# A change to a kernel

A Trainium2 kernel in Tile for eight cores. Each change is traced through the code before it is run; then its result is given, and at the end why.

## The inputs

From the reference program:

~~~python
kernel_name = 'mk_flamingo_gated_d1_seqx_r4_d19e44'
~~~

The reference program's inputs, by name, type and shape, before any split over the cores:

~~~text
x: bfloat16 [4, 512, 256]
ctx_768: bfloat16 [4, 1024, 192]
g_xattn: bfloat16 [1]
g_ffn: bfloat16 [1]
L0_xattn_Wq: bfloat16 [256, 256]
L0_xattn_bq: bfloat16 [256]
L0_xattn_Wk: bfloat16 [192, 256]
L0_xattn_bk: bfloat16 [256]
L0_xattn_Wv: bfloat16 [192, 256]
L0_xattn_bv: bfloat16 [256]
L0_xattn_Wo: bfloat16 [256, 256]
L0_xattn_bo: bfloat16 [256]
L0_ffn_norm_weight: bfloat16 [256]
L0_ffn_router_w: bfloat16 [8, 256]
L0_ffn_sw1: bfloat16 [256, 1024]
L0_ffn_sb1: bfloat16 [1024]
L0_ffn_sw2: bfloat16 [1024, 256]
L0_ffn_sb2: bfloat16 [256]
L0_ffn_ew1: bfloat16 [8, 256, 1024]
L0_ffn_eb1: bfloat16 [8, 1024]
L0_ffn_ew2: bfloat16 [8, 1024, 256]
L0_ffn_eb2: bfloat16 [8, 256]
~~~

## The kernel

This version passes the check below.

~~~python
import itertools
import concourse.bass as bass
import concourse.tile as tile
from concourse import mybir
from concourse.masks import make_identity
BF = mybir.dt.bfloat16
F32 = mybir.dt.float32
I32 = mybir.dt.int32
U32 = mybir.dt.uint32
ACT = mybir.ActivationFunctionType
ALU = mybir.AluOpType
X = mybir.AxisListType.X
SCORE_LIMIT = 64.0
WHY = "the values are counts of at most 256 selected slots"
def input_shard_spec():
    return {
        "x": (("core_a", "core_b"), "hbm", None),
        "ctx_768": (("core_a", "core_b"), None, None),
    }
def kernel(tc, ins, outs):
    nc = tc.nc
    P = 128
    PE, AC, DV, PL = (mybir.EngineType.PE, mybir.EngineType.Activation, mybir.EngineType.DVE,
                      mybir.EngineType.Pool)
    V, A, G, T = nc.vector, nc.scalar, nc.gpsimd, nc.tensor
    with (
        tc.sbuf_pool(name="const", bufs=1) as cp,
        tc.sbuf_pool(name="wts", bufs=1) as wp,
        tc.sbuf_pool(name="work", bufs=1) as sb,
        tc.sbuf_pool(name="pp", bufs=6) as pp,
        tc.sbuf_pool(name="rot", bufs=3) as rot,
        tc.sbuf_pool(name="sl", bufs=1) as sl,
        tc.psum_pool(name="ps_s", bufs=2) as ps_s,
        tc.psum_pool(name="ps_o", bufs=1) as ps_o,
        tc.psum_pool(name="ps_h", bufs=2) as ps_h,
        tc.psum_pool(name="ps_m", bufs=1) as ps_m,
        tc.block(schedule_with_timeline_sim=True),
    ):
        x_sb = sb.tile([P, 2, 256], BF, name="x_sb")
        nc.sync.dma_start(out=x_sb[:], in_=ins["x"][0].rearrange("(t p) d -> p t d", p=P))
        ctx_sb = sb.tile([P, 8, 192], BF, name="ctx_sb")
        for n in range(2):
            nc.sync.dma_start(out=ctx_sb[:, 4 * n:4 * n + 4, :],
                              in_=ins["ctx_768"][0].rearrange("(p j) d -> p j d", j=8)[:, 4 * n:4 * n + 4, :])
        wk = cp.tile([96, 2, 256], BF, name="wk")
        nc.sync.dma_start(out=wk[:], in_=ins["L0_xattn_Wk"][:].rearrange("(k p) n -> p k n", p=96))
        brow0 = cp.tile([4, P], BF, name="brow0")
        nc.sync.dma_start(out=brow0[0:2, :], in_=ins["L0_xattn_bq"][:].rearrange("(r c) -> r c", c=P))
        nc.sync.dma_start(out=brow0[2:4, :], in_=ins["L0_xattn_bk"][:].rearrange("(r c) -> r c", c=P))
        wq = cp.tile([P, 2, 256], BF, name="wq")
        nc.sync.dma_start(out=wq[:], in_=ins["L0_xattn_Wq"][:].rearrange("(k p) n -> p k n", p=P))
        wv = cp.tile([96, 2, 256], BF, name="wv")
        nc.sync.dma_start(out=wv[:], in_=ins["L0_xattn_Wv"][:].rearrange("(k p) n -> p k n", p=96))
        gb = cp.tile([P, 2], BF, name="gb")
        nc.sync.dma_start(out=gb[:, 0:1], in_=ins["g_xattn"][:].partition_broadcast(P))
        nc.sync.dma_start(out=gb[:, 1:2], in_=ins["g_ffn"][:].partition_broadcast(P))
        brow = cp.tile([P, P], BF, name="brow")
        NB_SB1, NB_EB2, NB_BO, NB_BV, NB_SB2, NB_NW = 64, 72, 88, 90, 92, 94
        wo = cp.tile([P, 2, 280], BF, name="wo")
        rw8 = cp.tile([8, 256], BF, name="rw8")
        eb8 = cp.tile([8, 256], BF, name="eb8")
        nc.sync.dma_start(out=brow[NB_BO:NB_BO + 2, :], in_=ins["L0_xattn_bo"][:].rearrange("(r c) -> r c", c=P))
        nc.sync.dma_start(out=brow[NB_BV:NB_BV + 2, :], in_=ins["L0_xattn_bv"][:].rearrange("(r c) -> r c", c=P))
        nc.sync.dma_start(out=brow[NB_SB2:NB_SB2 + 2, :], in_=ins["L0_ffn_sb2"][:].rearrange("(r c) -> r c", c=P))
        nc.sync.dma_start(out=brow[NB_NW:NB_NW + 2, :],
                          in_=ins["L0_ffn_norm_weight"][:].rearrange("(r c) -> r c", c=P))
        nc.sync.dma_start(out=brow[0:64, :], in_=ins["L0_ffn_eb1"][:].rearrange("e (r c) -> (e r) c", c=P))
        nc.sync.dma_start(out=brow[64:72, :], in_=ins["L0_ffn_sb1"][:].rearrange("(r c) -> r c", c=P))
        nc.sync.dma_start(out=brow[72:88, :], in_=ins["L0_ffn_eb2"][:].rearrange("e (r c) -> (e r) c", c=P))
        nc.sync.dma_start(out=rw8[:], in_=ins["L0_ffn_router_w"][:, :])
        nc.sync.dma_start(out=eb8[:], in_=ins["L0_ffn_eb2"][:, :])
        nc.sync.dma_start(out=wo[:, :, 0:256], in_=ins["L0_xattn_Wo"][:].rearrange("(k p) n -> p k n", p=P))
        w1 = [wp.tile([P, 2, 1024], BF, name=f"w1_{e}") for e in range(9)]
        w2 = [wp.tile([P, 8, 256], BF, name=f"w2_{e}") for e in range(9)]
        nc.sync.dma_start(out=w1[8][:], in_=ins["L0_ffn_sw1"][:].rearrange("(k p) n -> p k n", p=P))
        nc.sync.dma_start(out=w2[8][:], in_=ins["L0_ffn_sw2"][:].rearrange("(k p) n -> p k n", p=P))
        for e in range(8):
            nc.sync.dma_start(out=w1[e][:], in_=ins["L0_ffn_ew1"][e].rearrange("(k p) n -> p k n", p=P))
            nc.sync.dma_start(out=w2[e][:], in_=ins["L0_ffn_ew2"][e].rearrange("(k p) n -> p k n", p=P))
        man0 = tc.manual_schedule(engines={PE, DV, PL})
        man0.__enter__()
        warm = sb.tile([P, 1], F32, name="warm")
        wz = cp.tile([P, 256], BF, name="wz")
        V.memset(wz[:], 0.0)
        V.memset(warm[:], 0.0)
        A.activation(warm[:], warm[:], ACT.Exp)
        V.memset(brow[96:P, :], 0.0)
        zl = cp.tile([P, 280], BF, name="zl")
        V.memset(zl[:], 0.0)
        mhalf = cp.tile([P, 1], F32, name="mhalf")
        G.memset(mhalf[:], -0.5)
        ident = cp.tile([P, P], BF, name="ident")
        make_identity(nc, ident[:])
        hm = cp.tile([P, 8], F32, name="hm")
        G.memset(hm[:], 1.0)
        G.affine_select(out=hm[:], in_=hm[:], compare_op=ALU.is_ge, fill=0.0, base=0,
                        pattern=[[-16, 8]], channel_multiplier=1)
        G.affine_select(out=hm[:], in_=hm[:], compare_op=ALU.is_ge, fill=0.0, base=15,
                        pattern=[[16, 8]], channel_multiplier=-1)
        iota8 = cp.tile([P, 8], F32, name="iota8")
        G.iota(iota8[:], pattern=[[1, 8]], base=0, channel_multiplier=0, allow_small_or_imprecise_dtypes=True)
        va = sb.tile([P, 8, 16, 17], BF, name="va")
        G.memset(va[:, :, :, 16:17], 1.0)
        wu_ps = ps_s.tile([P, 1024], F32, tag="S", name="wu_ps")
        for i in range(12):
            T.matmul(wu_ps[:, 0:256], lhsT=wz[:, 0:P], rhs=wz[:], start=True, stop=True)
        st = sb.tile([P, 2, 6], F32, name="st")
        mv = sb.tile([P, 2, 2], F32, name="mv")
        rstd = sb.tile([P, 2], F32, name="rstd")
        xh = sb.tile([P, 2, 256], BF, name="xh")
        def ln_stats(t):
            V.bn_stats(out=st[:, t, :], in_=x_sb[:, t, :])
            V.bn_aggr(out=mv[:, t, :], in_=st[:, t, :])
            V.tensor_scalar_add(out=rstd[:, t:t + 1], in0=mv[:, t, 1:2], scalar1=1e-5)
            G.tensor_tensor(out=rstd[:, t:t + 1], in0=rstd[:, t:t + 1], in1=mhalf[:], op=ALU.pow)
        def x_hat(t):
            V.tensor_scalar(out=xh[:, t, :], in0=x_sb[:, t, :], scalar1=mv[:, t, 0:1], scalar2=rstd[:, t:t + 1],
                            op0=ALU.subtract, op1=ALU.mult)
        ln_stats(0)
        x_hat(0)
        cT = sb.tile([96, 2, 1024], BF, name="cT")
        def c_tr(n, k):
            c_ps = (ps_h, ps_s)[n].tile([96, 512], BF, tag="hS"[n], name="c_ps")
            for j in range(4):
                T.transpose(c_ps[:, j * P:(j + 1) * P], ctx_sb[:, n * 4 + j, k * 96:(k + 1) * 96], ident[:])
            return c_ps
        def c_out(n, k, c_ps):
            (A.copy, V.tensor_copy)[k](out=cT[:, k, n * 512:(n + 1) * 512], in_=c_ps[:])
        kT = sb.tile([P, 2, 1024], BF, name="kT")
        qT = sb.tile([P, 2, 256], BF, name="qT")
        qz = sb.tile([P, 2, 16, P], BF, name="qz")
        bt = cp.tile([P, 4], F32, name="bt")
        def k_half(m, n, eng):
            k_ps = ps_h.tile([P, 512], F32, tag="h", name="k_ps")
            for k in range(2):
                T.matmul(k_ps[:], lhsT=wk[:, k, m * P:(m + 1) * P], rhs=cT[:, k, n * 512:(n + 1) * 512],
                         start=(k == 0), stop=(k == 1))
            if eng is A:
                A.activation(kT[:, m, n * 512:(n + 1) * 512], k_ps[:], ACT.Identity, bias=bt[:, 2 + m:3 + m])
            else:
                V.tensor_scalar_add(out=kT[:, m, n * 512:(n + 1) * 512], in0=k_ps[:], scalar1=bt[:, 2 + m:3 + m])
        xT = sb.tile([P, 2, 2, P], BF, name="xT")
        def x_tr(t):
            xT_ps = ps_m.tile([P, 2, P], BF, tag="m", name="xT_ps")
            for k in range(2):
                T.transpose(xT_ps[:, k, :], xh[:, t, k * P:(k + 1) * P], ident[:])
            V.tensor_copy(out=xT[:, t, :, :], in_=xT_ps[:])
        def q_proj(t, m):
            q_ps = ps_m.tile([P, P], F32, tag="m", name="q_ps")
            for k in range(2):
                T.matmul(q_ps[:], lhsT=wq[:, k, m * P:(m + 1) * P], rhs=xT[:, t, k, :], start=(k == 0), stop=(k == 1))
            V.tensor_scalar_add(out=qT[:, m, t * P:(t + 1) * P], in0=q_ps[:], scalar1=bt[:, m:m + 1])
        last_mask = [None]
        def q_mask(t, h, eng):
            last_mask[0] = eng.tensor_scalar_mul(out=qz[:, t, h, :], in0=qT[:, h // 8, t * P:(t + 1) * P],
                                  scalar1=hm[:, h % 8:h % 8 + 1])
        first_v = None
        def v_proj(g):
            nonlocal first_v
            pool, tag = ((ps_o, "o"), (ps_m, "m"), (ps_h, "h"), (ps_h, "h"))[g]
            v_ps = pool.tile([P, 2, 256], F32, tag=tag, name="v_ps")
            for j in range(2):
                for k in range(2):
                    T.matmul(v_ps[:, j, :], lhsT=cT[:, k, (g * 2 + j) * P:(g * 2 + j + 1) * P], rhs=wv[:, k, :],
                             start=(k == 0), stop=(k == 1))
            first_v = V.tensor_copy(out=va[:, g * 2:g * 2 + 2, :, 0:16],
                                    in_=v_ps[:].rearrange("p j (h d) -> p j h d", d=16))
        c00 = c_tr(0, 0)
        c_out(0, 0, c00)
        c01 = c_tr(0, 1)
        c_out(0, 1, c01)
        c10 = c_tr(1, 0)
        c_out(1, 0, c10)
        x_tr(0)
        c11 = c_tr(1, 1)
        bt_ps = ps_o.tile([P, 4], BF, tag="o", name="bt_ps")
        T.transpose(bt_ps[:], brow0[:], ident[0:4, 0:4])
        c_out(1, 1, c11)
        V.tensor_copy(out=bt[:], in_=bt_ps[:])
        k_half(0, 0, A)
        q_proj(0, 0)
        q_mask(0, 0, V)
        q_mask(0, 1, V)
        k_half(0, 1, A)
        v_proj(0)
        iota_c = cp.tile([P, 256], BF, name="iota_c")
        G.iota(iota_c[:], pattern=[[1, 256]], base=0, channel_multiplier=0, allow_small_or_imprecise_dtypes=True)
        iota_b = cp.tile([P, P], BF, name="iota_b")
        G.iota(iota_b[:], pattern=[[1, P]], base=1, channel_multiplier=0, allow_small_or_imprecise_dtypes=True)
        tri = cp.tile([P, P], BF, name="tri")
        G.memset(tri[:], 1.0)
        G.affine_select(out=tri[:], in_=tri[:], compare_op=ALU.is_ge, fill=0.0, base=-1,
                        pattern=[[1, P]], channel_multiplier=-1)
        ones = cp.tile([P, P], BF, name="ones")
        last_const = G.memset(ones[:], 1.0)
        o_tiles = {}
        first_exp = []
        last_s = [None]
        def scores(t, h):
            m = h // 8
            s_ps = ps_s.tile([P, 8, P], F32, tag="S", name="s_ps")
            for j in range(8):
                last_s[0] = T.matmul(s_ps[:, j, :], lhsT=kT[:, m, j * P:(j + 1) * P], rhs=qz[:, t, h, :], start=True, stop=True)
            p_sb = pp.tile([P, 8, P], BF, tag="p", name="p_sb")
            first_exp.append(A.activation(p_sb[:], s_ps[:], ACT.Exp, scale=0.25))
            return p_sb
        zeroth = [scores(0, 0), scores(0, 1)]
        s_mark = last_s[0]
        v_proj(1)
        ln_stats(1)
        man0.__exit__(None, None, None)
        q_mask(0, 2, V)
        for h in range(3, 8):
            q_mask(0, h, G)
        def av(t, h, p_sb):
            if h == 0:
                o_tiles[t] = (ps_o, ps_m)[t].tile([P, 280], F32, tag="om"[t], name="o_ps")
                T.matmul(o_tiles[t][:, 0:272], lhsT=zl[:, 0:P], rhs=zl[:, 0:272], start=True, stop=False,
                         skip_group_check=True)
            for j in range(8):
                T.matmul(o_tiles[t][:, h * 17:(h + 1) * 17], lhsT=p_sb[:, j, :], rhs=va[:, j, h, :], start=False,
                         stop=(h == 15 and j == 7), skip_group_check=True)
        at = sb.tile([P, 2, 256], BF, name="at")
        rl = sb.tile([P, 2, 16], F32, name="rl")
        aT = sb.tile([P, 2, 2, P], BF, name="aT")
        def norm_heads(t, half):
            ov = o_tiles[t][:, 0:272].rearrange("p (h d) -> p h d", d=17)[:, half * 8:half * 8 + 8, :]
            V.reciprocal(out=rl[:, t, half * 8:half * 8 + 8], in_=ov[:, :, 16])
            V.tensor_mul(out=at[:, t, half * P:(half + 1) * P].rearrange("p (h d) -> p h d", d=16),
                         in0=ov[:, :, 0:16],
                         in1=rl[:, t, half * 8:half * 8 + 8].unsqueeze(2).to_broadcast([P, 8, 16]))
        def select(t, half):
            V.copy_predicated(out=at[:, t, half * P:(half + 1) * P], mask=slow[:].to_broadcast([P, P]),
                              data=slow_at[:, t, half * P:(half + 1) * P])
        def attention(t, hooks, ps):
            done = 0
            for h in range(16):
                for f in hooks.get(h, ()):
                    f()
                if h + 2 < 16:
                    ps.append(scores(t, h + 2))
                with tc.issue_after(last_s[0].ins):
                    while done < h - (1 if h < 8 else 0):
                        av(t, done, ps[done])
                        done += 1
            av(t, 15, ps[15])
        def rest_q():
            k_half(1, 0, V)
            q_proj(0, 1)
            for h in range(8, 16):
                q_mask(0, h, G)
            yield
            k_half(1, 1, V)
            x_hat(1)
            yield
            x_tr(1)
            yield
            for m in range(2):
                q_proj(1, m)
            for h in range(16):
                q_mask(1, h, G)
        tg = cp.tile([P, 2], F32, name="tg")
        btf = cp.tile([P, 72], F32, name="btf")
        colb = cp.tile([P, 4], BF, name="colb")
        nwb = cp.tile([P, 2, 256], F32, name="nwb")
        rwf = cp.tile([8, 256], F32, name="rwf")
        r3 = cp.tile([8, 3, 256], BF, name="r3")
        rw3 = cp.tile([P, 2, 24], BF, name="rw3")
        woT = cp.tile([P, 2, 256], BF, name="woT")
        wrf = cp.tile([P, 2, 8], F32, name="wrf")
        xb = sb.tile([P, 2, 256], F32, name="xb")
        lb = sb.tile([P, 8], F32, name="lb")
        xrT = sb.tile([P, 2, 256], BF, name="xrT")
        lx = sb.tile([P, 3, 8], F32, name="lx")
        def weight_work():
            with tc.issue_after(first_exp[0].ins):
                A.activation(tg[:], gb[:], ACT.Exp, scale=2.0)
            V.tensor_scalar_add(out=tg[:], in0=tg[:], scalar1=1.0)
            V.reciprocal(out=tg[:], in_=tg[:])
            V.tensor_scalar(out=tg[:], in0=tg[:], scalar1=-2.0, scalar2=1.0, op0=ALU.mult, op1=ALU.add)
            xr_ps = ps_h.tile([P, 2, 2, P], BF, tag="h", name="xr_ps")
            for t in range(2):
                for k in range(2):
                    T.transpose(xr_ps[:, k, t, :], x_sb[:, t, k * P:(k + 1) * P], ident[:])
            V.tensor_copy(out=xrT[:], in_=xr_ps[:].rearrange("p k t c -> p k (t c)"))
            yield
            bc_ps = ps_h.tile([P, P], BF, tag="h", name="bc_ps")
            T.transpose(bc_ps[:], brow[:], ident[:])
            V.tensor_copy(out=btf[:], in_=bc_ps[:, 0:72])
            V.tensor_copy(out=colb[:], in_=bc_ps[:, NB_BO:NB_BO + 4])
            nw_ps = ps_h.tile([P, 4, P], F32, tag="h", name="nw_ps")
            for i, r in enumerate((NB_NW, NB_NW + 1, NB_SB2, NB_SB2 + 1)):
                T.matmul(nw_ps[:, i, :], lhsT=ident[:, r:r + 1].to_broadcast([P, P]), rhs=brow[:], start=True, stop=True)
            V.tensor_copy(out=nwb[:], in_=nw_ps[:].rearrange("p (a b) c -> p a (b c)", a=2))
            yield
            V.tensor_mul(out=rwf[:], in0=rw8[:], in1=nwb[0:8, 0, :])
            for i in range(3):
                V.tensor_copy(out=r3[:, i, :], in_=rwf[:])
                if i < 2:
                    V.tensor_sub(out=rwf[:], in0=rwf[:], in1=r3[:, i, :])
            r3_ps = ps_h.tile([P, 2, 3, 8], BF, tag="h", name="r3_ps")
            for k in range(2):
                for i in range(3):
                    T.transpose(r3_ps[:, k, i, :], r3[:, i, k * P:(k + 1) * P], ident[0:8, 0:8])
            V.tensor_copy(out=rw3[:], in_=r3_ps[:].rearrange("p k i e -> p k (i e)"))
            yield
            lx_ps = ps_h.tile([P, 3, 24], F32, tag="h", name="lx_ps")
            for i in range(3):
                for k in range(2):
                    T.matmul(lx_ps[:, i, :], lhsT=(xrT[:, k, i * P:(i + 1) * P] if i < 2 else ones[:]), rhs=rw3[:, k, :],
                             start=(k == 0), stop=(k == 1))
            V.reduce_sum(out=lx[:], in_=lx_ps[:].rearrange("p a (i e) -> p a e i", i=3), axis=X)
            wT_ps = ps_h.tile([P, 2, 2, P], BF, tag="h", name="wT_ps")
            for o in range(2):
                for k in range(2):
                    T.transpose(wT_ps[:, o, k, :], wo[:, k, o * P:(o + 1) * P], ident[:])
            V.tensor_copy(out=woT[:], in_=wT_ps[:].rearrange("p o k c -> p o (k c)"))
            yield
            wr_ps = ps_h.tile([P, 2, 24], F32, tag="h", name="wr_ps")
            for k in range(2):
                for o in range(2):
                    T.matmul(wr_ps[:, k, :], lhsT=woT[:, o, k * P:(k + 1) * P], rhs=rw3[:, o, :], start=(o == 0),
                             stop=(o == 1))
            V.reduce_sum(out=wrf[:], in_=wr_ps[:].rearrange("p k (i e) -> p k e i", i=3), axis=X)
            for i in range(3):
                V.tensor_copy(out=wo[:, :, 256 + 8 * i:264 + 8 * i], in_=wrf[:])
                if i < 2:
                    V.tensor_sub(out=wrf[:], in0=wrf[:], in1=wo[:, :, 256 + 8 * i:264 + 8 * i])
        def weight_late():
            be_ps = ps_h.tile([P, 280], F32, tag="h", name="be_ps")
            for k in range(2):
                T.matmul(be_ps[:], lhsT=colb[:, 2 + k:3 + k].to_broadcast([P, P]), rhs=wo[:, k, :], start=(k == 0), stop=False,
                         skip_group_check=True)
            for k in range(2):
                T.matmul(be_ps[:, 256:280], lhsT=colb[:, k:k + 1].to_broadcast([P, P]), rhs=rw3[:, k, :], start=False, stop=False,
                         skip_group_check=True)
                T.matmul(be_ps[:, k * P:(k + 1) * P], lhsT=ident[:, NB_BO + k:NB_BO + k + 1].to_broadcast([P, P]),
                         rhs=brow[:], start=False, stop=(k == 1), skip_group_check=True)
            for t in range(2):
                V.scalar_tensor_tensor(out=xb[:, t, :], in0=be_ps[:, 0:256], scalar=tg[:, 0:1], in1=x_sb[:, t, :],
                                       op0=ALU.mult, op1=ALU.add)
            V.reduce_sum(out=lb[:], in_=be_ps[:, 256:280].rearrange("p (i e) -> p e i", i=3), axis=X)
            for t in range(2):
                V.scalar_tensor_tensor(out=lx[:, t, :], in0=lb[:], scalar=tg[:, 0:1], in1=lx[:, t, :],
                                       op0=ALU.mult, op1=ALU.add)
        slow = sb.tile([P, 1], I32, name="slow")
        slow_at = sb.tile([P, 2, 256], BF, name="slow_at")
        slow_v = []
        def guard():
            blk = cp.tile([P, 8, 16], BF, name="blk")
            with tc.issue_after(first_v.ins):
                V.tensor_copy(out=blk[:], in_=hm[:].unsqueeze(2).to_broadcast([P, 8, 16]))
            am = sb.tile([P, 2, 2], F32, name="am")
            V.tensor_reduce(out=am[:, 0, :], in_=kT[:], axis=X, op=ALU.max, apply_absolute_value=True)
            V.tensor_reduce(out=am[:, 1, :], in_=qT[:], axis=X, op=ALU.max, apply_absolute_value=True)
            ab = sb.tile([P, 2], BF, name="ab")
            V.tensor_mul(out=ab[:], in0=am[:, 0, :], in1=am[:, 1, :])
            bd_ps = ps_m.tile([P, 2], F32, tag="m", name="bd_ps")
            T.matmul(bd_ps[:], lhsT=blk[:].rearrange("p a b -> p (a b)"), rhs=ab[:], start=True, stop=True)
            yield
            ok = sb.tile([P, 2], BF, name="ok")
            V.tensor_scalar(out=ok[:], in0=bd_ps[:], scalar1=0.25, scalar2=SCORE_LIMIT, op0=ALU.mult, op1=ALU.is_le)
            ok_ps = ps_m.tile([P, 1], F32, tag="m", name="ok_ps")
            for m in range(2):
                T.matmul(ok_ps[:], lhsT=ones[:], rhs=ok[:, m:m + 1], start=(m == 0), stop=(m == 1))
            V.tensor_scalar(out=slow[:], in0=ok_ps[:], scalar1=255.5, scalar2=None, op0=ALU.is_lt)
            yield
            _, val = nc.values_load_multi_w_load_instructions(
                slow[0:1, 0:1], min_val=0, max_val=1, skip_runtime_bounds_check_because="the value is a comparison's result")
            slow_v.append(val[0])
        rq, ww, gd = rest_q(), weight_work(), guard()
        def step(g):
            def go():
                with tc.issue_after(last_s[0].ins):
                    next(g, None)
            return go
        def v_late(g):
            with tc.issue_after(s_mark.ins):
                v_proj(g)
        attention(0, {0: [lambda: v_late(2)], 1: [lambda: v_late(3)], 2: [step(rq)], 3: [step(rq)], 4: [step(rq)],
                      5: [step(rq), step(ww)], 6: [step(ww)], 7: [step(ww)], 8: [step(gd)], 9: [step(ww)],
                      10: [step(gd)], 11: [step(ww)], 12: [step(gd)]}, zeroth)
        for g in (rq, ww, gd):
            assert next(g, g) is g
        x2 = sb.tile([P, 2, 256], F32, name="x2")
        xc = sb.tile([P, 2, 256], F32, name="xc")
        nb = sb.tile([P, 2, 256], BF, name="nb")
        nT = sb.tile([P, 2, 2, P], BF, name="nT")
        mm = sb.tile([P, 2, 2, 8], BF, name="mm")
        gm = sb.tile([P, 2, 2, 8], BF, name="gm")
        ci = sb.tile([P, 2, 2, 8], I32, name="ci")
        pk = sb.tile([P, 2, 8], F32, name="pk")
        pos = sb.tile([P, 2, 2], F32, name="pos")
        w12 = sb.tile([P, 2, 2], F32, name="w12")
        def sm(shape, dt, name, t):
            return sb.tile(shape, dt, name=f"{name}{t}")
        nb_op = {}
        def post(t, pool, tag, mpool, mtag):
            if t == 0:
                a_ps = pool.tile([P, P], BF, tag=tag, name="a_ps")
                T.transpose(a_ps[:], at[:, t, P:256], ident[:])
                V.tensor_copy(out=aT[:, t, 1, :], in_=a_ps[:])
            else:
                norm_heads(1, 1)
                select(1, 1)
                a_ps = pool.tile([P, 2, P], BF, tag=tag, name="a_ps")
                for k in range(2):
                    T.transpose(a_ps[:, k, :], at[:, t, k * P:(k + 1) * P], ident[:])
                V.tensor_copy(out=aT[:, t, :, :], in_=a_ps[:])
            yield
            y_ps = mpool.tile([P, 280], F32, tag=mtag, name="y_ps")
            for k in range(2):
                T.matmul(y_ps[:], lhsT=aT[:, t, k, :], rhs=wo[:, k, :], start=(k == 0), stop=(k == 1))
            V.scalar_tensor_tensor(out=x2[:, t, :], in0=y_ps[:, 0:256], scalar=tg[:, 0:1], in1=xb[:, t, :],
                                   op0=ALU.mult, op1=ALU.add)
            st2 = sm([P, 6], F32, "st2", t)
            mv2 = sm([P, 2], F32, "mv2", t)
            lg = sm([P, 8], F32, "lg", t)
            V.bn_stats(out=st2[:], in_=x2[:, t, :])
            V.reduce_sum(out=lg[:], in_=y_ps[:, 256:280].rearrange("p (i e) -> p e i", i=3), axis=X)
            V.bn_aggr(out=mv2[:], in_=st2[:])
            V.scalar_tensor_tensor(out=lg[:], in0=lg[:], scalar=tg[:, 0:1], in1=lx[:, t, :], op0=ALU.mult, op1=ALU.add)
            V.scalar_tensor_tensor(out=lg[:], in0=lx[:, 2, :], scalar=mv2[:, 0:1], in1=lg[:], op0=ALU.mult,
                                   op1=ALU.subtract, reverse1=True)
            u2 = sm([P, 1], F32, "u2", t)
            r2 = sm([P, 1], F32, "r2", t)
            V.tensor_scalar(out=u2[:], in0=mv2[:, 1:2], scalar1=1e-5, scalar2=1e-8, op0=ALU.add, op1=ALU.mult)
            mx = sm([P, 8], F32, "mx", t)
            ix = sm([P, 8], U32, "ix", t)
            V.max(out=mx[:], in_=lg[:])
            V.tensor_add(out=u2[:], in0=u2[:], in1=mv2[:, 1:2])
            G.tensor_tensor(out=r2[:], in0=u2[:], in1=mhalf[:], op=ALU.pow)
            V.max_index(out=ix[:], in_max=mx[:], in_values=lg[:])
            i8 = iota8[:].unsqueeze(1).to_broadcast([P, 2, 8])
            ib = ix[:, 0:2].unsqueeze(2).to_broadcast([P, 2, 8])
            V.tensor_tensor(out=mm[:, t, :, :], in0=i8, in1=ib, op=ALU.is_equal)
            V.tensor_tensor(out=gm[:, t, :, :], in0=i8, in1=ib, op=ALU.is_gt)
            mk = sm([P, 8], F32, "mk", t)
            mko = V.tensor_add(out=mk[:], in0=mm[:, t, 0, :], in1=mm[:, t, 1, :])
            with tc.issue_after(mko.ins):
                V.scalar_tensor_tensor(out=xc[:, t, :], in0=x2[:, t, :], scalar=mv2[:, 0:1], in1=nwb[:, 0, :],
                                       op0=ALU.subtract, op1=ALU.mult)
            yield
            r_ps = pool.tile([P, 3, 8], F32, tag=tag, name="r_ps")
            for i, (l, r) in enumerate(((ones, mm), (tri, mm), (ones, gm))):
                for k in range(2):
                    T.matmul(r_ps[:, i, :], lhsT=l[:], rhs=r[:, t, k, :], start=(k == 0), stop=(k == 1))
            V.tensor_scalar_max(out=ci[0:1, t, 0, :], in0=r_ps[0:1, 0, :], scalar1=1.0)
            V.scalar_tensor_tensor(out=pk[:, t, :], in0=r_ps[:, 1, :], scalar=1.0, in1=mk[:], op0=ALU.add, op1=ALU.mult)
            V.tensor_copy(out=ci[0:1, t, 1, :], in_=r_ps[0:1, 2, :])
            rk = sm([P, 3, 8], F32, "rk", t)
            V.tensor_copy(out=rk[:], in_=r_ps[:])
            nb_op[t] = V.tensor_scalar_mul(out=nb[:, t, :], in0=xc[:, t, :], scalar1=r2[:])
            yield
            n_ps = pool.tile([P, 2, P], BF, tag=tag, name="n_ps")
            for k in range(2):
                T.transpose(n_ps[:, k, :], nb[:, t, k * P:(k + 1) * P], ident[:])
            if t == 1:
                A.copy(out=nT[:, t, :, :], in_=n_ps[:])
            else:
                V.tensor_copy(out=nT[:, t, :, :], in_=n_ps[:])
            tmp = sm([P, 2, 8], F32, "tmp", t)
            V.tensor_add(out=rk[:, 0, :], in0=rk[:, 1, :], in1=rk[:, 2, :])
            V.tensor_mul(out=tmp[:], in0=mm[:, t, :, :], in1=rk[:, 0, :].unsqueeze(1).to_broadcast([P, 2, 8]))
            V.reduce_sum(out=pos[:, t, :], in_=tmp[:], axis=X)
            w = w12[:, t, :]
            nr = sm([P, 1], F32, "nr", t)
            V.tensor_scalar_mul(out=nr[:], in0=r2[:], scalar1=-1.0)
            A.activation(w, mx[:, 0:2], ACT.Exp, scale=nr[:])
        x2b = sb.tile([P, 2, 256], F32, name="x2b")
        mine = [sb.tile([P, 256], BF, name=f"mine{t}") for t in range(2)]
        every = [sb.tile([P, 8, 256], BF, name=f"every{t}") for t in range(2)]
        Ge = sb.tile([P, 2, 8, P], BF, name="Ge")
        Xe = sb.tile([P, 2, 8, 2, P], BF, name="Xe")
        eoS = [sb.tile([P, 8, 2, P], BF, name=f"eoS{t}") for t in range(2)]
        with tc.issue_after(last_mask[0].ins):
            G.memset(slow_at[:], 0.0)
        for t in range(2):
            with tc.issue_after(last_mask[0].ins):
                G.memset(eoS[t][:], 0.0)
        eoT = [sb.tile([P, 2, 384], BF, name=f"eoT{t}") for t in range(2)]
        GT = sb.tile([P, 2, 2, P], BF, name="GT")
        wdT = sb.tile([8, 2, P], BF, name="wdT")
        eo = sb.tile([P, 2, 2, 256], BF, name="eo")
        hS = sb.tile([P, 2, 8, P], BF, name="hS")
        def shared_l1(t, g, ev):
            h_ps = ps_h.tile([P, 4, P], F32, tag="h", name="h_ps")
            for jj in range(4):
                j = g * 4 + jj
                for k in range(2):
                    T.matmul(h_ps[:, jj, :], lhsT=w1[8][:, k, j * P:(j + 1) * P], rhs=nT[:, t, k, :],
                             start=(k == 0), stop=(k == 1))
            for jj in range(4):
                j = g * 4 + jj
                b = btf[:, NB_SB1 + j:NB_SB1 + j + 1]
                if ev is A:
                    A.activation(hS[:, t, j, :], h_ps[:, jj, :], ACT.Relu, bias=b)
                else:
                    V.tensor_scalar(out=hS[:, t, j, :], in0=h_ps[:, jj, :], scalar1=b, scalar2=0.0, op0=ALU.add,
                                    op1=ALU.max)
        def shared_l2(t):
            y_ps = bank([P, 256], "ysh_ps")
            for j in range(8):
                T.matmul(y_ps[:], lhsT=hS[:, t, j, :], rhs=w2[8][:, j, :], start=(j == 0), stop=(j == 7))
            with tc.issue_after(relu_op[0].ins):
                V.scalar_tensor_tensor(out=x2b[:, t, :], in0=nwb[:, 1, :], scalar=tg[:, 1:2], in1=x2[:, t, :],
                                       op0=ALU.mult, op1=ALU.add)
            V.scalar_tensor_tensor(out=x2b[:, t, :], in0=y_ps[:], scalar=tg[:, 1:2], in1=x2b[:, t, :],
                                   op0=ALU.mult, op1=ALU.add)
        def gather(t, evs, e2s=range(4)):
            for e2 in e2s:
                x_ps = ps_h.tile([P, 2, 2, P], F32, tag="h", name="x_ps")
                for i in range(2):
                    e = 2 * e2 + i
                    V.tensor_scalar(out=Ge[:, t, e, :], in0=iota_b[:], scalar1=pk[:, t, e:e + 1], scalar2=None,
                                    op0=ALU.is_equal)
                    for k in range(2):
                        T.matmul(x_ps[:, i, k, :], lhsT=nb[:, t, k * P:(k + 1) * P], rhs=Ge[:, t, e, :], start=True,
                                 stop=True)
                if evs[e2 % 2] is A:
                    A.copy(out=Xe[:, t, 2 * e2:2 * e2 + 2, :, :], in_=x_ps[:])
                else:
                    V.tensor_copy(out=Xe[:, t, 2 * e2:2 * e2 + 2, :, :], in_=x_ps[:])
        regs = {}
        def load_counts(t):
            _, cnt = nc.values_load_multi_w_load_instructions(
                ci[0:1, t, 0, :], engines=[PE, DV, AC], min_val=1, max_val=P,
                skip_runtime_bounds_check_because=WHY)
            _, offs = nc.values_load_multi_w_load_instructions(
                ci[0:1, t, 1, :], engines=[PL], min_val=0, max_val=256,
                skip_runtime_bounds_check_because=WHY)
            if t == 1:
                _, last = nc.values_load_multi_w_load_instructions(
                    ci[0:1, t, 1, 6:8], engines=[DV], min_val=0, max_val=256,
                    skip_runtime_bounds_check_because=WHY)
                offs = offs[:6] + last
            r = {"off": offs}
            for name, eng, base, step in (("pe_r", T, 0, []), ("pe_b", T, 8, None), ("dv_2", V, 0, [(P, 2)]),
                                          ("dv_4", V, 8, [(P, 4)]), ("ac_4", A, 0, [(P, 4)]) if t == 0 else ("ac_1", A, 0, [])):
                r[name] = [eng.shape_register(16 * t + base + e) for e in range(8)]
                for g in range(2):
                    es = range(4 * g, 4 * g + 4)
                    eng.move_shape([r[name][e] for e in es],
                                   [[(0, cnt[e])] if step is None else [(1, cnt[e])] + step for e in es])
            if t == 1:
                r["ac_4"] = {7: A.shape_register(8)}
                A.move_shape([r["ac_4"][7]], [[(1, cnt[7]), (P, 4)]])
            regs[t] = r
        def bias_dyn(t, out, r, e):
            T.matmul(out.shape_from_register(regs[t]["pe_r"][e]), lhsT=brow[:],
                     rhs=ident[:, r:r + 1].to_broadcast([P, P]).shape_from_register(regs[t]["pe_b"][e]),
                     start=True, stop=False)
        hid = {}
        banks = itertools.cycle(((ps_m, "m"), (ps_o, "o")))
        def bank(shape, name):
            pool, tag = next(banks)
            return pool.tile(shape, F32, tag=tag, name=name)
        relu_op = [None]
        def expert_l1(t, e, ev, col=False):
            r = regs[t]
            n = r["pe_r"][e]
            h = hid[t, e] = rot.tile([P, 8, P], BF, tag=f"hR{t}", name="hR")
            h_ps = ps_s.tile([P, 8, P], F32, tag="S", name="h_ps")
            for j in range(8):
                if j >= 4 or not col:
                    bias_dyn(t, h_ps[:, j, :], e * 8 + j, e)
                for k in range(2):
                    T.matmul(h_ps[:, j, :].shape_from_register(n), lhsT=w1[e][:, k, j * P:(j + 1) * P],
                             rhs=Xe[:, t, e, k, :].shape_from_register(n), start=(j < 4 and col and k == 0), stop=(k == 1))
            if ev is not A:
                relu_op[0] = V.tensor_scalar_max(out=h[:, 4:8, :].shape_from_register(r["dv_4"][e]),
                                    in0=h_ps[:, 4:8, :].shape_from_register(r["dv_4"][e]), scalar1=0.0)
            if not col:
                A.activation(h[:, 0:4, :].shape_from_register(r["ac_4"][e]),
                             h_ps[:, 0:4, :].shape_from_register(r["ac_4"][e]), ACT.Relu)
            for j in range(4 if col else 0):
                A.activation(h[:, j, :].shape_from_register(r["ac_1"][e]),
                             h_ps[:, j, :].shape_from_register(r["ac_1"][e]), ACT.Relu,
                             bias=btf[:, e * 8 + j:e * 8 + j + 1])
            if ev is A:
                A.activation(h[:, 4:8, :].shape_from_register(r["ac_4"][e]),
                             h_ps[:, 4:8, :].shape_from_register(r["ac_4"][e]), ACT.Relu)
        def expert_l2(t, e, copy):
            r = regs[t]
            n = r["pe_r"][e]
            h = hid[t, e]
            eo_ps = bank([P, 2, P], "eo_ps")
            for oh in range(2):
                for j in range(8):
                    T.matmul(eo_ps[:, oh, :].shape_from_register(n), lhsT=w2[e][:, j, oh * P:(oh + 1) * P],
                             rhs=h[:, j, :].shape_from_register(n), start=(j == 0), stop=(j == 7))
            V.tensor_copy(out=eoS[t][:, e, :, :].shape_from_register(r["dv_2"][e]),
                          in_=eo_ps[:].shape_from_register(r["dv_2"][e]))
            copy.tensor_copy(out=eoT[t][:, :, bass.ds(r["off"][e], P)], in_=eoS[t][:, e, :, :])
        sel = {}
        def weights(t):
            g12 = sm([P, 2, 256], BF, "g12", t)
            wd = sm([P, 2, 8], BF, "wd", t)
            w, nr = w12[:, t, :], sm([P, 1], F32, "nrw", t)
            V.tensor_scalar_add(out=w, in0=w, scalar1=1.0)
            V.reciprocal(out=w, in_=w)
            V.scalar_tensor_tensor(out=nr[:], in0=w12[:, t, 0:1], scalar=1e-6, in1=w12[:, t, 1:2], op0=ALU.add,
                                   op1=ALU.add)
            V.reciprocal(out=nr[:], in_=nr[:])
            V.tensor_scalar_mul(out=w, in0=w, scalar1=nr[:])
            V.tensor_mul(out=wd[:], in0=mm[:, t, :, :], in1=w12[:, t, :].unsqueeze(2).to_broadcast([P, 2, 8]))
            for i in range(2):
                V.tensor_scalar(out=g12[:, i, :], in0=iota_c[:], scalar1=pos[:, t, i:i + 1],
                                scalar2=w12[:, t, i:i + 1], op0=ALU.is_equal, op1=ALU.mult)
            sel[t] = (g12, wd)
        def combine_w(t):
            g12, wd = sel[t]
            gt_ps = ps_h.tile([P, 3, P], F32, tag="h", name="gt_ps")
            for i in range(2):
                T.matmul(gt_ps[0:8, 2, :], lhsT=wd[:, i, :], rhs=ident[:], start=(i == 0), stop=(i == 1))
            for c in range(2):
                for i in range(2):
                    T.matmul(gt_ps[:, c, :], lhsT=g12[:, i, c * P:(c + 1) * P], rhs=ident[:], start=(i == 0),
                             stop=(i == 1))
            copy = (V.tensor_copy, A.copy)[t]
            copy(out=GT[:, t, :, :], in_=gt_ps[:, 0:2, :])
            copy(out=wdT[:, t, :], in_=gt_ps[0:8, 2, :])
        def combine_t(t):
            if t == 0:
                et_ps = ps_h.tile([P, 2, 256], BF, tag="h", name="et_ps")
                for c in range(2):
                    for oh in range(2):
                        T.transpose(et_ps[:, c, oh * P:(oh + 1) * P], eoT[t][:, oh, c * P:(c + 1) * P], ident[:])
                V.tensor_copy(out=eo[:, t, :, :], in_=et_ps[:])
                return
            for c in range(2):
                et_ps = ps_h.tile([P, 256], BF, tag="h", name="et_ps")
                for oh in range(2):
                    T.transpose(et_ps[:, oh * P:(oh + 1) * P], eoT[t][:, oh, c * P:(c + 1) * P], ident[:])
                (V.tensor_copy, A.copy)[c](out=eo[:, t, c, :], in_=et_ps[:])
        def combine_y(t):
            y_ps = bank([P, 256], "yr_ps")
            T.matmul(y_ps[:], lhsT=wdT[:, t, :], rhs=eb8[:], start=True, stop=False)
            for c in range(2):
                T.matmul(y_ps[:], lhsT=GT[:, t, c, :], rhs=eo[:, t, c, :], start=False, stop=(c == 1))
            V.scalar_tensor_tensor(out=mine[t][:], in0=y_ps[:], scalar=tg[:, 1:2], in1=x2b[:, t, :],
                                   op0=ALU.mult, op1=ALU.add)
        ov = outs[0].rearrange("b (hf t p) d -> p (b hf) t d", hf=2, t=2, p=P)
        def exchange(t):
            with tc.collective(replica_groups=[list(range(8))], shared_outs=[every[t][:]], sems=1) as cc:
                (recv,) = cc.sems
                cc.remote_dma_broadcast_einops(every[t][:], mine[t][:], remote_sem=recv, repeat="R p f -> S p R f")
                cc.wait_inc(recv, 16, acquire=[every[t][:]])
            for i, eng in enumerate((nc.sync, nc.scalar if t == 1 else nc.sync)):
                eng.dma_start(out=ov[:, 4 * i:4 * i + 4, t], in_=every[t][:, 4 * i:4 * i + 4, :])
        def exchange_halves(t):
            rows = [slice(32 * q, 32 * q + 32) for q in range(4)]
            with tc.collective(replica_groups=[list(range(8))], shared_outs=[every[t][r] for r in rows], sems=4) as cc:
                for r, sem in zip(rows, cc.sems):
                    cc.remote_dma_broadcast_einops(every[t][r], mine[t][r], remote_sem=sem, repeat="R p f -> S p R f")
                for r, sem in zip(rows, cc.sems):
                    cc.wait_inc(sem, 16, acquire=[every[t][r]])
            for r, eng in zip(rows, (nc.sync, nc.scalar) * 2):
                eng.dma_start(out=ov[r, :, t], in_=every[t][r])
        def tr_half0(t, pool, tag):
            a_ps = pool.tile([P, P], BF, tag=tag, name="a_ps")
            T.transpose(a_ps[:], at[:, t, 0:P], ident[:])
            V.tensor_copy(out=aT[:, t, 0, :], in_=a_ps[:])
        first = [scores(1, 0), scores(1, 1)]
        with tc.issue_after(last_s[0].ins):
            weight_late()
        with tc.If(slow_v[0] != 0):
            with tc.For_i(0, 2, 1) as tt:
                with tc.For_i(0, 2, 1) as gg:
                    with tc.For_i(0, 8, 1) as hh:
                        f_ps = ps_s.tile([P, 1024], F32, tag="S", name="f_ps")
                        for n in range(2):
                            T.matmul(f_ps[:, n * 512:(n + 1) * 512],
                                     lhsT=qz[:].rearrange("p t h c -> p (t h) c")[:, bass.ds(tt * 16 + gg * 8 + hh, 1), :].rearrange(
                                         "p a b -> p (a b)"),
                                     rhs=kT[:, bass.ds(gg, 1), n * 512:(n + 1) * 512].rearrange("p a b -> p (a b)"), start=True, stop=True)
                        f_sc = sl.tile([P, 1024], F32, name="f_sc")
                        f_mx = sl.tile([P, 1], F32, name="f_mx")
                        f_l = sl.tile([P, 1], F32, name="f_l")
                        V.tensor_scalar(out=f_sc[:], in0=f_ps[:], scalar1=0.25, scalar2=-10000.0, op0=ALU.mult,
                                        op1=ALU.max)
                        V.tensor_scalar_min(out=f_sc[:], in0=f_sc[:], scalar1=10000.0)
                        V.reduce_max(out=f_mx[:], in_=f_sc[:], axis=X)
                        V.tensor_scalar_mul(out=f_mx[:], in0=f_mx[:], scalar1=-1.0)
                        f_p = sl.tile([P, 8, P], BF, name="f_p")
                        A.activation(f_p[:].rearrange("p a b -> p (a b)"), f_sc[:], ACT.Exp, bias=f_mx[:],
                                     accum_out=f_l[:])
                        f_t = ps_h.tile([P, 8, P], BF, tag="h", name="f_t")
                        for j in range(8):
                            T.transpose(f_t[:, j, :], f_p[:, j, :], ident[:])
                        f_pt = sl.tile([P, 8, P], BF, name="f_pt")
                        V.tensor_copy(out=f_pt[:], in_=f_t[:])
                        f_o = ps_m.tile([P, 16], F32, tag="m", name="f_o")
                        for j in range(8):
                            T.matmul(f_o[:], lhsT=f_pt[:, j, :],
                                     rhs=va[:, j, bass.ds(gg * 8 + hh, 1), 0:16].rearrange("p a b -> p (a b)"),
                                     start=(j == 0), stop=(j == 7))
                        V.reciprocal(out=f_l[:], in_=f_l[:])
                        V.tensor_scalar_mul(out=slow_at[:].rearrange("p t c -> p (t c)")[:, bass.ds((tt * 16 + gg * 8 + hh) * 16, 16)], in0=f_o[:],
                                            scalar1=f_l[:])
        norm_heads(0, 0)
        select(0, 0)
        norm_heads(0, 1)
        select(0, 1)
        p0 = post(0, ps_h, "h", ps_o, "o")
        def behind(f):
            def go():
                with tc.issue_after(last_s[0].ins):
                    f()
            return go
        attention(1, {1: [behind(lambda: tr_half0(0, ps_h, "h"))], 2: [step(p0)], 3: [step(p0)], 7: [step(p0)],
                      9: [step(p0)], 10: [behind(lambda: gather(0, (V, V), (0,)))],
                      11: [behind(lambda: gather(0, (V, V), (1,)))], 12: [behind(lambda: gather(0, (V, V), (2,)))],
                      13: [behind(lambda: gather(0, (V, V), (3,))), lambda: norm_heads(1, 0), lambda: select(1, 0)]},
                  first)
        assert next(p0, p0) is p0
        weights(0)
        with tc.manual_schedule(engines={PE, AC}):
            load_counts(0)
            p1 = post(1, ps_h, "h", ps_o, "o")
            expert_l1(0, 0, A)
            next(p1)
            expert_l1(0, 1, A)
            next(p1)
            expert_l2(0, 0, G)
            expert_l1(0, 2, A)
            expert_l2(0, 1, G)
            shared_l1(0, 0, A)
            expert_l2(0, 2, G)
            next(p1)
            expert_l1(0, 3, A)
            expert_l1(0, 4, A)
            list(p1)
            expert_l2(0, 3, G)
            gather(1, (A, V), (0, 1))
            expert_l1(0, 5, A)
            expert_l2(0, 4, G)
            gather(1, (A, V), (2, 3))
            expert_l1(0, 6, V)
            expert_l2(0, 5, G)
            shared_l1(0, 1, A)
            expert_l1(0, 7, V)
            expert_l2(0, 6, G)
            load_counts(1)
            expert_l1(1, 0, V, True)
            expert_l2(0, 7, G)
            expert_l1(1, 1, V, True)
            combine_w(0)
            expert_l2(1, 0, G)
            with tc.issue_after(relu_op[0].ins):
                weights(1)
            expert_l1(1, 2, V, True)
            shared_l2(0)
            expert_l2(1, 1, G)
            combine_t(0)
            expert_l1(1, 3, V, True)
            shared_l1(1, 0, A)
            expert_l2(1, 2, G)
            expert_l1(1, 4, V, True)
            combine_y(0)
            shared_l1(1, 1, V)
            expert_l2(1, 3, G)
            expert_l1(1, 5, V, True)
            expert_l2(1, 4, G)
            expert_l1(1, 6, V, True)
            shared_l2(1)
            expert_l2(1, 5, G)
            expert_l1(1, 7, V)
            expert_l2(1, 6, V)
            combine_w(1)
            expert_l2(1, 7, V)
            combine_t(1)
            combine_y(1)
        exchange(0)
        exchange_halves(1)
~~~

## The check

Each version is built for the chip and then run in the instruction-level simulator with its race detector on. The run must end, and the outputs must be finite and agree with the reference within bounds. A version can fail by a data race, a semaphore race, a deadlock, NaN or inf, wrong values, a read of memory that it has not written, or a refusal by the build. The simulator fills memory that was never written with NaN and refuses most reads of bytes that still belong to an earlier tile. Tile gives a tile its slot at its first write; tiles of one tag take their slots in the order in which the code first writes them, while other ready work may be reordered; a deadlock over slots is found when the kernel is built.

## Change 1, to the kernel above

~~~diff
--- before.py
+++ after.py
@@ -55,15 +55,16 @@
         nc.sync.dma_start(out=gb[:, 0:1], in_=ins["g_xattn"][:].partition_broadcast(P))
         nc.sync.dma_start(out=gb[:, 1:2], in_=ins["g_ffn"][:].partition_broadcast(P))
         brow = cp.tile([P, P], BF, name="brow")
-        NB_SB1, NB_EB2, NB_BO, NB_BV, NB_SB2, NB_NW = 64, 72, 88, 90, 92, 94
+        NB_SB1, NB_EB2, NB_BO, NB_BV = 64, 72, 88, 90
         wo = cp.tile([P, 2, 280], BF, name="wo")
         rw8 = cp.tile([8, 256], BF, name="rw8")
         eb8 = cp.tile([8, 256], BF, name="eb8")
         nc.sync.dma_start(out=brow[NB_BO:NB_BO + 2, :], in_=ins["L0_xattn_bo"][:].rearrange("(r c) -> r c", c=P))
         nc.sync.dma_start(out=brow[NB_BV:NB_BV + 2, :], in_=ins["L0_xattn_bv"][:].rearrange("(r c) -> r c", c=P))
-        nc.sync.dma_start(out=brow[NB_SB2:NB_SB2 + 2, :], in_=ins["L0_ffn_sb2"][:].rearrange("(r c) -> r c", c=P))
-        nc.sync.dma_start(out=brow[NB_NW:NB_NW + 2, :],
-                          in_=ins["L0_ffn_norm_weight"][:].rearrange("(r c) -> r c", c=P))
+        nc.sync.dma_start(out=brow[92:96, :], in_=ins["L0_ffn_eb2"][0:2, :].rearrange("e (r c) -> (e r) c", c=P))
+        nwb = cp.tile([P, 2, 256], BF, name="nwb")
+        nc.sync.dma_start(out=nwb[:, 0, :], in_=ins["L0_ffn_norm_weight"][:].partition_broadcast(P))
+        nc.sync.dma_start(out=nwb[:, 1, :], in_=ins["L0_ffn_sb2"][:].partition_broadcast(P))
         nc.sync.dma_start(out=brow[0:64, :], in_=ins["L0_ffn_eb1"][:].rearrange("e (r c) -> (e r) c", c=P))
         nc.sync.dma_start(out=brow[64:72, :], in_=ins["L0_ffn_sb1"][:].rearrange("(r c) -> r c", c=P))
         nc.sync.dma_start(out=brow[72:88, :], in_=ins["L0_ffn_eb2"][:].rearrange("e (r c) -> (e r) c", c=P))
@@ -183,6 +184,7 @@
         q_mask(0, 1, V)
         k_half(0, 1, A)
         v_proj(0)
+        v_proj(1)
         iota_c = cp.tile([P, 256], BF, name="iota_c")
         G.iota(iota_c[:], pattern=[[1, 256]], base=0, channel_multiplier=0, allow_small_or_imprecise_dtypes=True)
         iota_b = cp.tile([P, P], BF, name="iota_b")
@@ -206,7 +208,6 @@
             return p_sb
         zeroth = [scores(0, 0), scores(0, 1)]
         s_mark = last_s[0]
-        v_proj(1)
         ln_stats(1)
         man0.__exit__(None, None, None)
         q_mask(0, 2, V)
@@ -262,7 +263,6 @@
         tg = cp.tile([P, 2], F32, name="tg")
         btf = cp.tile([P, 72], F32, name="btf")
         colb = cp.tile([P, 4], BF, name="colb")
-        nwb = cp.tile([P, 2, 256], F32, name="nwb")
         rwf = cp.tile([8, 256], F32, name="rwf")
         r3 = cp.tile([8, 3, 256], BF, name="r3")
         rw3 = cp.tile([P, 2, 24], BF, name="rw3")
@@ -288,10 +288,6 @@
             T.transpose(bc_ps[:], brow[:], ident[:])
             V.tensor_copy(out=btf[:], in_=bc_ps[:, 0:72])
             V.tensor_copy(out=colb[:], in_=bc_ps[:, NB_BO:NB_BO + 4])
-            nw_ps = ps_h.tile([P, 4, P], F32, tag="h", name="nw_ps")
-            for i, r in enumerate((NB_NW, NB_NW + 1, NB_SB2, NB_SB2 + 1)):
-                T.matmul(nw_ps[:, i, :], lhsT=ident[:, r:r + 1].to_broadcast([P, P]), rhs=brow[:], start=True, stop=True)
-            V.tensor_copy(out=nwb[:], in_=nw_ps[:].rearrange("p (a b) c -> p a (b c)", a=2))
             yield
             V.tensor_mul(out=rwf[:], in0=rw8[:], in1=nwb[0:8, 0, :])
             for i in range(3):
@@ -719,28 +715,28 @@
             load_counts(0)
             p1 = post(1, ps_h, "h", ps_o, "o")
             expert_l1(0, 0, A)
-            next(p1)
             expert_l1(0, 1, A)
             next(p1)
             expert_l2(0, 0, G)
+            next(p1)
             expert_l1(0, 2, A)
             expert_l2(0, 1, G)
             shared_l1(0, 0, A)
             expert_l2(0, 2, G)
+            expert_l1(0, 3, A)
             next(p1)
-            expert_l1(0, 3, A)
             expert_l1(0, 4, A)
+            expert_l2(0, 3, G)
             list(p1)
-            expert_l2(0, 3, G)
-            gather(1, (A, V), (0, 1))
             expert_l1(0, 5, A)
             expert_l2(0, 4, G)
-            gather(1, (A, V), (2, 3))
+            gather(1, (A, V), (0, 1))
             expert_l1(0, 6, V)
             expert_l2(0, 5, G)
-            shared_l1(0, 1, A)
+            gather(1, (A, V), (2, 3))
             expert_l1(0, 7, V)
             expert_l2(0, 6, G)
+            shared_l1(0, 1, A)
             load_counts(1)
             expert_l1(1, 0, V, True)
             expert_l2(0, 7, G)
~~~

### Trace

1. The diff, in order.
 - Constants NB_SB2 and NB_NW go.
 - `brow[92:96, :]` gets four rows of `L0_ffn_eb2` instead of sb2 and the norm weight.
 - `nwb` becomes a BF tile [128,2,256] in `cp`, filled by two `partition_broadcast` DMAs on the sync queue.
 - `v_proj(1)` (PSUM tag "m") moves from after `zeroth` to right after `v_proj(0)`.
 - The F32 `nwb` and the `nw_ps` block (tag "h", four matmuls, one copy) go.
 - In the last manual section, the `next(p1)`, `list(p1)`, `gather(1, ...)` and `shared_l1(0, 1, A)` calls shift (tags "h", "o", engines PE and ACT fixed in order).

2. Rows 92 to 95 of `brow`. Are they still written and finite? `brow` is read whole: `T.transpose(bc_ps[:], brow[:], ident[:])`, `rhs=brow[:]` in `weight_late`, `lhsT=brow[:]` in `bias_dyn`. An unwritten row would make these matmuls read memory that the kernel has not written. The new source `[0:2, :]` rearranged "e (r c) -> (e r) c" with c=128 is 2·2 = 4 rows of 128, which matches `brow[92:96, :]`. Coverage is 0–63 eb1, 64–71 sb1, 72–87 eb2, 88–89 bo, 90–91 bv, 92–95 eb2 again, 96–127 memset. All 128 rows are written. The contents of 92–95 are picked by nobody: `btf` takes columns 0:72, `colb` takes 88:92, `be_ps` picks rows 88 and 89, and `bias_dyn` picks e*8+j, at most 63. Rows 92–95 always meet a zero of `ident`.

3. Leftover uses of the removed names. NB_SB2 and NB_NW appear in the two removed DMAs and in the removed `nw_ps` loop only. NB_SB1, NB_BO and NB_BV stay defined. No NameError arises.

4. `nwb` values. The old path loaded the same vectors into BF `brow` on the sync queue. The Trainium skill's DMA page gives casting during DMA to the GpSimd queue alone, so the passing DMA shows that the sources are already bf16. The identity matmul then copied exact bf16 values to F32. A direct bf16 broadcast therefore holds the same numbers: index 0 is the norm weight (old a=0: rows 94, 95), index 1 is sb2 (old a=1: rows 92, 93). The order agrees with the new DMAs.

5. Legality of the `nwb` DMAs. The source is 256 elements broadcast over 128 partitions, with step 0 on the source only; the destination `nwb[:, 0, :]` is [128,256], naming each element once. The form is the one used for `gb`. The last dim is contiguous, and each of the 128 rows is 512 bytes, so descriptor counts are small.

6. Readers of `nwb`: `V.tensor_mul(out=rwf[:], in0=rw8[:], in1=nwb[0:8, 0, :])`, the `xc` op, and the `x2b` op with `in0=nwb[:, 1, :]`. VectorE converts inputs to fp32 internally; both SBUF inputs start at partition 0 in each case; scalars `mv2` and `tg` remain F32. Outputs keep their dtype. The tile is made and DMA-written at the top, before every reader, so Tile sees the read-after-write. The partition cost falls from 2048 to 1024 bytes.

7. `weight_work` without `nw_ps`. Is the yield count intact? The `yield` after the block stays, giving 4 yields. Calls at hooks 5, 6, 7, 9, 11 are five `next`, the fifth running to the end, and `assert next(g, g) is g` holds. Tag "h" loses one tile between `bc_ps` and `r3_ps`; its two slots still free after their VectorE copies. The removed copy's wait is replaced by the DMA's wait on `nwb`.

8. `v_proj(1)` early. `(ps_m, "m")` has one slot: [128,2,256] F32 is 2048 bytes, one bank. Earlier "m" tiles are `xT_ps`, then `q_ps` of `q_proj(0, 0)`. The last reader of `q_ps` is the `qT` add on VectorE, which in the fixed VectorE order precedes both v copies. PE order is q_proj, k_half(0,1), v0, v1, scores; PE waits for v1's slot only on VectorE work already ahead. That VectorE work needs `bt`, written before. No cycle.
 Operands: g=1 reads `cT` columns 256 to 511, written by `c_out(0, 0)` and `c_out(0, 1)`; `wv` is loaded. The output `va[:, 2:4, :, 0:16]` is disjoint from the ones column.
 Does `first_v` change for `guard`? By hook 8, `v_late(2)` and `v_late(3)` have overwritten it; it still names g=3's copy.

9. `p1` stages. `post` has 3 yields: A (norm, select, `a_ps`), B (`y_ps` in "o", top-2), C (`r_ps`, `ci`, `pk`, `nb`), D (`n_ps`, `nT`, weights Exp). New positions: A after l1(0,1), B after l2(0,0), C after l1(0,3), D by `list` after l2(0,3). Three `next` and one `list` run all four.

10. Tag "m" there. `o_tiles[1]` sits in "m", and `expert_l2(0, 0, G)` takes "m" as the first of the `banks` cycle. Is the last read of `o_tiles[1]` written before it? `norm_heads(1, 1)` is in stage A, now still before l2(0,0). PE then waits at l2(0,0) on a VectorE op depending only on `av(1, 15)`, already issued.

11. Tag "o": stage B's `y_ps`, then l2(0,1), then l2(0,3), and so on. Formerly the order was the same, since l2(0,0) uses "m". `y_ps` is freed by the `x2` and `lg` reads on VectorE, which need nothing later on PE. Stage B needs `aT` from A and `wo`.

12. Tag "h": `a_ps`, shared(0,0), `r_ps`, `n_ps`, x_ps ×2, x_ps ×2, shared(0,1), then combine. This is the former order exactly. Each is evacuated by an instruction before the tile two later: for example x_ps of e2=0 by `A.copy`, which sits in ACT order after l1(0,5)'s relus, whose matmuls PE issues before the gather. Last case: shared(0,1) needs e2=2's ACT copy, placed before l1(0,7)'s relu. No backward wait.

13. Tag "hR0" (3 slots) and "S" (2 slots): the l1/l2 sequence is unchanged: 0,1 | 0 | 2 | 1,2 | 3,4 | 3 | 5 | 4 | 6 | 5 | 7 | 6. At most two hidden tiles are live.

14. Reads moved relative to writers. `gather(1, ...)` reads `nb` and `pk` from C, before both gathers. All four e2 groups precede `expert_l1(1, 0, V, True)`, so `Xe` is filled. `load_counts(1)` reads `ci` from C, long before. `shared_l1(0, 1, A)` writes `hS[:, 0, 4:8]` before `shared_l2(0)` and reads `nT[:, 0]`, done in attention. `weights(1)` follows D's Exp. `relu_op[0]` is untouched by shared_l1, so the `issue_after` anchors stay the same.

15. Weighing. No fault was met. The riskiest spots are the "m" slot at `expert_l2(0, 0, G)`, closed by stage A's `norm_heads(1, 1)` coming first, and rows 92–95 of `brow`, closed by the new eb2 DMA. Residual doubt concerns unseen builder behaviour around `partition_broadcast` and scheduling. The forecast is a pass.

Verdict before the run: it passes the check (chance of passing: 90 in 100).

### Result

The version passed the check.

## Why change 1 passed

A near version read memory that it had not written, or went out of bounds:

~~~text
concourse.bass_interp.WorkerFailure: Worker process crashed during simulation: 1 (exit code 1), 2 (exit code 1), 3 (exit code 1), 4 (exit code 1), 5 (exit code 1), 6 (exit code 1), 7 (exit code 1), 8 (exit code 1)
Worker 1 raised RuntimeError: Attempt to read data for sbuf tensor brow_142 (id: 13) accessed memory that's partially uninitialized
(The other workers' errors are in this exception's `raised`, and on stderr.)
~~~

From that version to this one:

~~~diff
--- before.py
+++ after.py
@@ -62,4 +62,5 @@
         nc.sync.dma_start(out=brow[NB_BO:NB_BO + 2, :], in_=ins["L0_xattn_bo"][:].rearrange("(r c) -> r c", c=P))
         nc.sync.dma_start(out=brow[NB_BV:NB_BV + 2, :], in_=ins["L0_xattn_bv"][:].rearrange("(r c) -> r c", c=P))
+        nc.sync.dma_start(out=brow[92:96, :], in_=ins["L0_ffn_eb2"][0:2, :].rearrange("e (r c) -> (e r) c", c=P))
         nwb = cp.tile([P, 2, 256], BF, name="nwb")
         nc.sync.dma_start(out=nwb[:, 0, :], in_=ins["L0_ffn_norm_weight"][:].partition_broadcast(P))
~~~

The change takes the norm weight and `sb2` out of `brow`, so rows 92 to 95 lose their two writers while the tile is still read whole: `T.transpose(bc_ps[:], brow[:], ident[:])`, `rhs=brow[:]` in `weight_late`, and `lhsT=brow[:]` in `bias_dyn`. `V.memset(brow[96:P, :], 0.0)` starts at 96, the eb2 load `brow[72:88, :]` ends at 88, and the bo and bv loads fill 88 to 91, so nothing else covers them.

The line that keeps it right is `nc.sync.dma_start(out=brow[92:96, :], in_=ins["L0_ffn_eb2"][0:2, :]...)`: 2 rows of 256 become 4 rows of 128. The values are filler. `btf` takes columns 0:72, `colb` takes 88:92, and the one-hot columns of `ident` pick rows 88, 89 or e*8+j, at most 63; finite filler meets only zeros there.

The near version differs by that one line, and its message names `brow_142` as "partially uninitialized". The rule is the check's refusal of unwritten bytes. The message names the tensor, not the instruction.

The values moved to `nwb` stay the same, since the old path put them through the BF tile `brow`. The reordered `p1` keeps `norm_heads(1, 1)` before `expert_l2(0, 0, G)` takes the "m" slot.

On a chip. No chip run of this version is shown, and a pass in the simulator leaves that open.

The trace in hindsight. The forecast was right. Step 2 decided it: it counted the rows of `brow`, 92–95 included, and named the whole-tile reads that need them.

Step 2 has a false sentence, "Rows 92–95 always meet a zero of `ident`": in `T.transpose(bc_ps[:], brow[:], ident[:])` they meet the ones of `ident` and land in columns 92 to 95 of `bc_ps`. That does no harm, since only columns 0:72 and 88:92 of `bc_ps` are read.

The counts of steps 12 and 13 hold: `shared_l1(0, 0, A)` comes after two `next(p1)` calls and before the third, as it did formerly, and at most two hidden tiles of `hR0` are live at once.

The pass settles the doubts about `partition_broadcast` and scheduling.

To carry over. When a change moves some rows of a packed tile elsewhere, list every read that still takes the whole tile, and check that the vacated rows get finite data before the first such read, even if nothing selects their values.
